# A change to a kernel

A Trainium2 kernel in raw Bass. Each change is traced through the code before it is run; then its result is given, and at the end why.

## The inputs

The reference program's inputs, by name, type and shape:

~~~text
x: float32 [64, 64, 1024]
cond_128: float32 [64, 128]
fside_S_0: float32 [64]
L0_cond_W0: float32 [128, 128]
L0_cond_b0: float32 [128]
L0_cond_W1: float32 [128, 128]
L0_cond_b1: float32 [128]
L0_cond_W2: float32 [128, 8]
L0_cond_b2: float32 [8]
L0_cond_weight: float32 [8, 64, 64, 1]
L0_cond_bias_k: float32 [8, 64]
L0_ffn_weight: float32 [1024, 1024]
L0_ffn_bias: float32 [1024]
L1_cond_weight: float32 [64, 16, 9]
L1_cond_c_weight: float32 [64, 128]
L1_ffn_W_q: int32 [1024, 1024]
L1_ffn_scale: float16 [1024, 8]
L1_ffn_zero: float16 [1024, 8]
L1_ffn_bias: float16 [1024]
~~~

## The kernel

This version passes the check below. Parts that the changes do not touch are left out, as marked.

~~~python
import concourse.bass as bass
from concourse import mybir
from contextlib import ExitStack
def adaln_ffn_kernel(nc, x, cond, fside, cw0, cb0, cw1, cb1, cw2, cb2, cwk, cbk,
                     f0w, f0b, convw, ctxw, f1q, f1s, f1z, f1b, out):
    fp32, bf16, fp16 = mybir.dt.float32, mybir.dt.bfloat16, mybir.dt.float16
    i32, i16 = mybir.dt.int32, mybir.dt.int16
    ALU, ACT, AX = mybir.AluOpType, mybir.ActivationFunctionType, mybir.AxisListType
    B, C, L = x.shape
    P = 128
    T = B * C // P
    NB = P // C
    K = cwk.shape[0]
    D = cond.shape[1]
    CG, TAPS = convw.shape[1], convw.shape[2]
    G = C // CG
    R8 = P // CG
    S = L // R8
    PAD = TAPS // 2
    KT = L // P
    NG = f1s.shape[1]
    H = 512
    BG = NB * G
    SW = S + 2
    FP8_MAX, FP8_STEP = 448.0, 2.0 ** 20
    FP8_LEAST = 1.5 * 2.0 ** -6 * FP8_STEP
    assert (T, KT, R8, S, BG, D, L) == (32, 8, 8, 128, 8, P, 2 * H)
    x_t = x.rearrange("(t b) c l -> t (b c) l", b=NB)
    out_t = out.rearrange("(t b) c l -> t (b c) l", b=NB)
    ctx = ExitStack()
    with ctx:
        def sb(name, shape, dt):
# ... lines 33 to 39 stand in the diff
        f1T = sb("f1T", [P, KT, L], fp16)
        work = sb("work", [P, 9232], fp32)
        fixed = sb("fixed", [P, L], fp32)
        small = sb("small", [P, L], fp16)
        taps16 = sb("taps16", [P, 2, 2, G, R8, CG], fp16)
        consts = sb("consts", [P, 176], fp32)
        ident = sb("ident", [P, P], fp32)
        stat = sb("stat", [P, 48], fp32)
        def slot(n, k=1):
            return Y[:, n * L:(n + k) * L]
        def slot_dyn(t):
            return Y[:, bass.ds(t * L, L)]
        def mix_src(m, par, b):
            return pair[m][par * C:(par + 1) * C, :].rearrange("p (j t b) -> p b t j", t=T, b=NB)[:, b]
        def mix_dst(m, par, b):
            o = b * C + 32 * m + par
            return mixw[b * C:(b + 1) * C, :, o:o + 31:2]
        def held(eng, value):
            return value if isinstance(value, int) else eng.snap(value)
        def w0c(r):
            return fixed[:, (r % 2) * H:(r % 2 + 1) * H].bitcast(bf16)
        def w1i(n):
            return (slot(16 + n) if n < 5 else work[:, (n * L):(n + 1) * L]).bitcast(i32)
        def w1c(n):
            at = (8 * L, 7 * L, W0_SLOT, W0_SLOT, W0_SLOT + 1, 8 * L, 5 * L, 6 * L)[n]
            words = slot(at)[:, n % 2 * H:(n % 2 + 1) * H] if 2 <= n < 5 else work[:, at:at + H]
            return words.bitcast(fp16)
# ... lines 67 to 80 stand in the diff
        wz = [work[:, 4096 + n * H:4096 + (n + 1) * H].bitcast(bf16) for n in range(2)]
        mw0, mw1 = mlp[:, 0:128], mlp[:, 128:256]
        emb, ctw = mlp[0:B, 256:384], mlp[:, 384:512]
        embT, ctwT = mlp[:, 512:576], mlp[:, 576:704]
        h0T, h1T = mlp[:, 704:768], mlp[:, 768:832]
        mw2 = mlp[:, 832:840]
        att = mlp[0:B, 840:848]
        attT = mlp[0:K, 848:912]
        rowb = mlp[0:1, 976:984]
        mb0, mb1 = (f0T[0:1, R8 - 2, n * 2 * P:(n + 1) * 2 * P].bitcast(fp32) for n in range(2))
        ex = mlp[0:B, 986:994]
        fcol = mlp[:, 994:995]
        convraw = work[:, 9088:9088 + CG * TAPS].rearrange("p (c k) -> p c k", c=CG)
        mbk2 = f0T[0:K, R8 - 1, 0:2 * P].bitcast(fp32)
        zs = small[:, 7 * P:8 * P]
        zero_of = lambda n: zs[:, n:KT * NG:KT]
        scale_of = lambda n: zs[:, KT * NG + n:2 * KT * NG:KT]
        zst = f0T[0:KT, 4:6, :].bitcast(fp16)
        expo = [work[:, n * H:(n + 1) * H].bitcast(bf16) for n in range(2)]
        qn = [work[:, L + n * H:L + (n + 1) * H].bitcast(bf16) for n in range(2)]
        qT = [work[:, 2 * L + n * H:2 * L + (n + 1) * H].bitcast(bf16).rearrange("p (k m) -> p k m", k=KT)
              for n in range(2)]
        wsum = work[:, 3 * L:4 * L]
        o = 4 * L
        split = work[:, o:o + R8 * SW].bitcast(fp16).rearrange("p (r s e) -> p r s e", r=R8, e=2)
        o += R8 * SW
        convin = work[:, o:o + BG * SW].bitcast(fp16).rearrange("p (g s e) -> p g s e", g=BG, e=2)
        o += BG * SW
        y1s = [work[:, o + n * L:o + (n + 1) * L].bitcast(fp16).rearrange("p (e k m) -> p e k m", e=2, k=KT)
               for n in range(2)]
        NS = 3 * TAPS
        NC = NS + 2
        shifted = work[0:NC, o:o + L]
        b1_row = work[0:1, o + L:o + L + H].bitcast(fp16)
        b1_wide = fixed[0:1, :]
        assert o + 2 * L <= 8704
        ctxcol = consts[:, 0:T]
        window = consts[:, 32:32 + 2 * R8]
# ... lines 119 to 121 left out
        tapsum, tapsum2 = tapcols[:, 0:NS:3], tapcols[:, 1:NS:3]
        combT = work[0:NC, 8704:8704 + 2 * P]
# ... lines 124 to 128 left out
        part_max, w_part = stat[:, 40:41], stat[:, 33:34]
        w_rows = stat[:, 20:20 + R8]
        x_inv, w_inv = stat[:, 36:37], stat[:, 37:38]
        x_mul, w_mul = stat[:, 38:39], stat[:, 39:40]
        acc_neg = stat[:, 42:43]
        x_wide = consts[:, 80:81]
        nmax, rsum, rinv = stat[0:B, 43:44], stat[0:B, 44:45], stat[0:B, 45:46]
        gelu_probe = stat[:, 41:42]
        w_all, x_all = stat[0:1, 46:47], stat[0:1, 47:48]
        ones = work[0:1, 8960:8960 + P]
        ident_b = small[:, 0:P].bitcast(bf16)
# ... lines 140 to 146 stand in the diff
        ld_x = [sem(f"ld_x{n}") for n in range(T)]
        ones_made = sem("ones_made")
        ident_zero = sem("ident_zero")
        mixw_zero = sem("mixw_zero")
        taps_zero = sem("taps_zero")
        window_zero = sem("window_zero")
        windowp_ones = sem("windowp_ones")
        agg_done = sem("agg_done")
        qT_in = [sem(f"qT_in{n}") for n in range(2)]
        ident_made = sem("ident_made")
        ident_cast = sem("ident_cast")
# ... lines 158 to 164 stand in the diff
        mix_mm = sem("mix_mm")
        mix_even = sem("mix_even")
        mix_odd = sem("mix_odd")
        zs_mm = sem("zs_mm")
        zs_ev = sem("zs_ev")
        w1_less = sem("w1_less")
        first_v = sem("first_v")
        first_wide = sem("first_wide")
        first_bits = sem("first_bits")
# ... lines 174 to 180 stand in the diff
        w_step = sem("w_step")
        w0v = sem("w0v")
        w0q = sem("w0q")
        w1d = sem("w1d")
        wT_mm = sem("wT_mm")
        wT_ev = sem("wT_ev")
        mixed = sem("mixed")
        mixed_ev = sem("mixed_ev")
        mixed_red = sem("mixed_red")
# ... lines 190 to 192 left out
        tapsum_red = sem("tapsum_red")
        tapcols_made = sem("tapcols_made")
# ... lines 195 to 211 left out
        hi_done = sem("hi_done")
        lo_done = sem("lo_done")
        split_out = sem("split_out")
        split_in = sem("split_in")
        conv_done = sem("conv_done")
        yhi_done = sem("yhi_done")
        ylo_done = sem("ylo_done")
        seeded = sem("seeded")
# ... lines 220 to 227 stand in the diff
                turn_order.append(("w0", turns0[t]))
            if t in turns1:
                turn_order.append(("w1", turns1[t]))
        def turn_at(kind, n):
            return turn_order.index((kind, n))
        block = ctx.enter_context(nc.Block())
        @block.sync
        def _(sp):
            row = lambda a: a.rearrange("(a n) -> a n", a=1)
            f0_rows = f0w.rearrange("(r s) l -> s r l", r=R8)
            def load_mixing(t):
                sp.dma_start(slot(t), x_t[t]).then_inc(ld_x[t], 16)
            def load_w0(r):
                sp.dma_start(w0f[:, r, :], f0_rows[:, r, :]).then_inc(ld_w0[r], 16)
            def load_w1(n):
                sp.dma_start(w1i(n), f1q[n * P:(n + 1) * P, :]).then_inc(ld_f1[n], 16)
# ... lines 244 to 280 stand in the diff
            load_mixing(23)
            for r in range(R8):
                sp.wait_ge(w0q, r + 1)
                if r < 2:
                    sp.wait_ge(wT_mm, turn_at("w1", 3 + r) + 1)
                load_mixing(W0_SLOT + r)
            def load_x(t, n):
                sp.dma_start(slot_dyn(t), x_t[t]).then_inc(ld_x2[n], 16)
# ... lines 289 to 333 left out
            for h in range(2):
                sp.wait_ge(res_done, 2 * T - 1 + h)
                sp.dma_start(out_t[T - 1, :, h * H:(h + 1) * H], slot(T - 1)[:, h * H:(h + 1) * H])\
                    .then_inc(stored, 16)
            sp.wait_ge(stored, 16 * (T + 1))
        @block.gpsimd
        def _(pool):
            nc.gpsimd.memset(ident[:, :], 0.0).then_inc(ident_zero, 1)
            nc.gpsimd.memset(ones, 1.0).then_inc(ones_made, 1)
# ... lines 343 to 349 stand in the diff
            nc.gpsimd.memset(tapcols[:, NC + 2:NC + 3], 1.0).then_inc(tapcols_made, 1)
            nc.gpsimd.memset(window, 0.0).then_inc(window_zero, 1)
# ... lines 352 to 371 stand in the diff
                pool.wait_ge(zs_ev, 1)
                pool.wait_ge(w1_less, n + 1)
                nc.gpsimd.tensor_tensor(grp(w1c(n)), grp(w1c(n)), wide(scale_of(n)), ALU.mult).then_inc(w1d, 1)
            def round_w0(r):
                if r >= 2:
# ... lines 377 to 397 stand in the diff
            pool.wait_ge(w0q, R8)
            pool.wait_ge(wT_mm, turn_at("w1", 6) + 1)
            nc.gpsimd.memset(split[:, 0:4, S:SW, :], 0.0).then_inc(pads, 1)
            nc.gpsimd.memset(split[:, 4:8, 0:1, :], 0.0).then_inc(pads, 1)
            nc.gpsimd.memset(split[:, 4:8, S + 1:SW, :], 0.0).then_inc(pads, 1)
            pool.wait_ge(wT_mm, 2 * KT)
            pool.wait_ge(ld["b1"], 16)
            nc.gpsimd.tensor_copy(b1_wide, b1_row).then_inc(b1_cast, 1)
            pool.dma_start(shifted[NS:NS + 1, :], row(f0b)).then_inc(ld["b0"], 16)
            pool.wait_ge(b1_cast, 1)
            pool.dma_start(shifted[NS + 1:NC, :], b1_wide).then_inc(ld["b0"], 16)
        @block.scalar
        def _(act):
            act.dma_start(wkf, cwk.rearrange("k (c o) i a -> (k c) (o i a)", c=KC)).then_inc(ld["wk"], 16)
            row = lambda a: a.rearrange("(a n) -> a n", a=1)
            act.dma_start(mw1, cw1).then_inc(ld["mw1"], 16)
            act.dma_start(mb1, row(cb1)).then_inc(ld["mw1"], 16)
            act.dma_start(mw2, cw2).then_inc(ld["mw2"], 16)
            act.dma_start(rowb, row(cb2)).then_inc(ld["mw2"], 16)
            act.wait_ge(ident_made, 1)
            nc.scalar.activation(gelu_probe, ident[:, 0:1], ACT.Gelu).then_inc(ident_cast, 1)
            act.wait_ge(mlp_mm, 1)
# ... lines 420 to 427 stand in the diff
            nc.scalar.activation(h1T, ps[2][:, 0:B], ACT.Gelu).then_inc(mlp_ev, 1)
            act.wait_ge(mlp_ev, 4)
            nc.scalar.activation(ex, ps[3][0:B, 0:K], ACT.Exp, bias=nmax, accum_out=rsum).then_inc(mlp_ev, 1)
            act.wait_ge(attp_mm, 1)
# ... lines 432 to 437 stand in the diff
                for b in range(NB):
                    ev = nc.scalar.copy(mix_dst(m, 0, b), mix_src(m, 0, b))
                ev.then_inc(mix_even, 1)
            cols = lambda a, r: a[r, 0:B].rearrange("p (t b) -> p b t", b=NB)
            act.wait_ge(mlp_mm, 6)
            for b in range(NB):
                r = slice(b * C, (b + 1) * C)
                nc.scalar.copy(aggcol[r, :], ps[6][r, 320:384].rearrange("p (t b) -> p b t", b=NB)[:, b])\
                    .then_inc(agg_done, 1)
            def keep_mixed(t):
                act.wait_ge(mixed, t + 1)
                nc.scalar.activation(slot(t), pair[t % 2][:, :], ACT.Identity, bias=aggcol[:, t:t + 1])\
                    .then_inc(mixed_ev, 1)
            def keep_turned(dst, dt, at):
                act.wait_ge(wT_mm, at + 1)
                pb = ps[4 + at % 2][:, :].bitcast(dt).rearrange("p (k q) -> p k q", k=KT)
                nc.scalar.copy(dst, pb).then_inc(wT_ev, 1)
            def keep_w0(r):
                keep_turned(f0T[:, :, r * P:(r + 1) * P], bf16, turn_at("w0", r))
            def keep_w1(n):
                keep_turned(f1T[:, :, n * P:(n + 1) * P], fp16, turn_at("w1", n))
            def scale_w0(r):
                if r >= 2:
                    act.wait_ge(w0q, r - 1)
                nc.scalar.activation(wz[r % 2], w0f[:, r, :], ACT.Copy, scale=w_mul).then_inc(w0v, 1)
# ... lines 463 to 469 left out
            def first_scaled(t):
                for h in range(2):
                    c = slice(h * H, (h + 1) * H)
# ... lines 473 to 475 left out
                    nc.scalar.activation(slot(t)[:, c], slot(t)[:, c], ACT.Copy, scale=x_mul).then_inc(first_v, 1)
            def keep_first_q(t, h):
                pb = ps[4 + h][:, 0:H // 2].bitcast(bf16).rearrange("p (k m) -> p k m", k=KT // 2)
# ... lines 479 to 481 left out
                nc.scalar.copy(qT[t % 2][:, 4 * h:4 * h + 4, :], pb).then_inc(qT_in[t % 2], 8)
            def hi(t):
# ... lines 484 to 486 left out
                for h in range(2):
                    if h == 0:
                        act.wait_ge(split_out, 16 * t)
                    r = slice(4 * h, 4 * h + 4)
                    nc.scalar.copy(split[:, r, h:h + S, 0], v[:, r, :]).then_inc(hi_done, 1)
            def yhi(t, n):
                for b in range(NB):
                    act.wait_ge(conv_done, 2 * t + b + 1)
                    nc.scalar.copy(y1s[n][:, 0, :, b * C:(b + 1) * C].rearrange("p r (g a) -> p g r a", g=G),
                                   ps[4 + b][:, :].rearrange("p (g r a) -> p g r a", g=G, r=R8)).then_inc(yhi_done, 1)
            def keep_sums(h):
                act.wait_ge(shifted_mm, h + 1)
                nc.scalar.copy(shifted[0:NS, h * H:(h + 1) * H], ps[h][0:NS, :]).then_inc(shifted_ev, 1)
            def keep_fixed(h):
                c = slice(h * H, (h + 1) * H)
                act.wait_ge(fixed_mm, h + 1)
                nc.scalar.copy(fixed[:, c], ps[2 + h][:, :]).then_inc(fixed_ev, 1)
                act.wait_ge(wsum_mm, h + 1)
                nc.scalar.copy(wsum[:, c], ps[6 + h][:, :]).then_inc(fixed_ev, 1)
            act.wait_ge(zs_mm, 1)
            nc.scalar.copy(zs, ps[5][:, 0:P // 2].bitcast(fp16)).then_inc(zs_ev, 1)
# ... lines 508 to 518 stand in the diff
                    keep_w1(turns1[t])
                if t == 12:
                    act.wait_ge(mlp_mm, 7)
# ... lines 522 to 528 stand in the diff
                            .then_inc(ctx_done, 1)
                if t == 18:
                    act.wait_ge(tapsum_mm, 1)
                    nc.scalar.copy(combT, ps[7][0:NC, H - 2 * P:H]).then_inc(tapsum_made, 1)
            keep_sums(0)
            first_scaled(0)
            first_scaled(1)
            keep_first_q(0, 0)
            keep_sums(1)
# ... lines 538 to 561 left out
        def round_offset(dve, src, z, mul, step, n0):
# ... lines 563 to 567 left out
            nc.vector.scalar_tensor_tensor(out=src, in0=src, scalar=mul, in1=z, op0=ALU.mult, op1=ALU.add)\
                .then_inc(step, 1)
        @block.vector
        def _(dve):
            dve.wait_ge(ld["wk"], 16)
            nc.vector.tensor_copy(wkp[:, 0, :], wkf).then_inc(wk_parts, 1)
            dve.wait_ge(wk_parts, 1)
            nc.vector.tensor_tensor(wkr, wkf, wkp[:, 0, :], ALU.subtract).then_inc(wk_parts, 1)
            dve.wait_ge(wk_parts, 2)
            nc.vector.tensor_copy(wkp[:, 1, :], wkr).then_inc(wk_parts, 1)
            dve.wait_ge(wk_parts, 3)
            nc.vector.tensor_tensor(wkp[:, 2, :], wkr, wkp[:, 1, :], ALU.subtract).then_inc(wk_parts, 1)
            def largest_w0(r):
# ... lines 581 to 590 stand in the diff
            nc.vector.tensor_scalar(att, ex, rinv, None, ALU.mult).then_inc(mlp_ev, 1)
            thrice = lambda a: a.unsqueeze(1).to_broadcast([B, 3, K])
            dve.wait_ge(mlp_ev, 7)
            nc.vector.tensor_copy(attp[:, 0], thrice(att)).then_inc(att_parts, 1)
            dve.wait_ge(att_parts, 1)
            nc.vector.tensor_tensor(attr, att, attp[:, 0, 0, :], ALU.subtract).then_inc(att_parts, 1)
            dve.wait_ge(att_parts, 2)
            nc.vector.tensor_copy(attp[:, 1], thrice(attr)).then_inc(att_parts, 1)
            dve.wait_ge(att_parts, 3)
            nc.vector.tensor_tensor(attp[:, 2], thrice(attr), attp[:, 1], ALU.subtract).then_inc(att_parts, 1)
# ... lines 601 to 605 left out
            def place_odd(m):
                dve.wait_ge(mix_mm, m + 1)
                for b in range(NB):
                    ev = nc.vector.tensor_copy(mix_dst(m, 1, b), mix_src(m, 1, b))
                ev.then_inc(mix_odd, 1)
            def largest_mixed(n):
                t, k = groups[n]
                dve.wait_ge(mixed_ev, t + k)
                nc.vector.tensor_reduce(stat[:, n:n + 1], slot(t, k), AX.X, ALU.max,
                                        apply_absolute_value=True).then_inc(mixed_red, 1)
            def less_w1(n):
                dve.wait_ge(zs_ev, 1)
                dve.wait_ge(ld_f1[n], 16)
                if 2 <= n < 5:
                    dve.wait_ge(w0q, n // 4 + 1)
                if n == 5:
                    dve.wait_ge(wT_mm, turn_at("w1", 0) + 1)
                if n >= 6:
                    dve.wait_ge(w1_less, n)
# ... lines 625 to 636 stand in the diff
            largest_mixed(0)
            dve.wait_ge(w_pe, 1)
            nc.vector.tensor_reduce(w_all, ps[7][0:1, 0:P], AX.X, ALU.max).then_inc(w_red, 1)
            dve.wait_ge(w_pe, 2)
            scales(w_inv, w_mul, ps[7][:, 128:129], w_step)
# ... lines 642 to 656 stand in the diff
            nc.vector.tensor_reduce(part_max, amax_t, AX.X, ALU.max).then_inc(mixed_red, 1)
            dve.wait_ge(x_pe, 1)
            nc.vector.tensor_reduce(x_all, ps[7][0:1, 0:P], AX.X, ALU.max).then_inc(mixed_red, 1)
            dve.wait_ge(x_pe, 2)
            scales(x_inv, x_mul, ps[7][:, 128:129], x_step)
            def first_widen(t):
                for h in range(2):
                    c = slice(h * H, (h + 1) * H)
                    if t == 2:
                        dve.wait_ge(first_q, 2)
                    if t == 0:
                        nc.vector.tensor_scalar(expo[0][:, c], slot(0)[:, c], x_mul, FP8_STEP, ALU.mult, ALU.mult)\
                            .then_inc(first_wide, 1)
                    else:
                        dve.wait_ge(first_v, 2 * t + h + 1)
                        nc.vector.tensor_scalar(expo[t % 2][:, c], slot(t)[:, c], FP8_STEP, None, ALU.mult)\
# ... lines 673 to 678 left out
            def first_quantise(t):
                for h in range(2):
                    c = slice(h * H, (h + 1) * H)
                    z, v = expo[t % 2][:, c], slot(t)[:, c]
                    dve.wait_ge(first_bits, 2 * t + h + 1)
                    dve.wait_ge(first_v, 2 * t + h + 1)
                    nc.vector.scalar_tensor_tensor(out=v, in0=z, scalar=FP8_LEAST, in1=v, op0=ALU.max, op1=ALU.add)\
# ... lines 686 to 689 left out
                    nc.vector.scalar_tensor_tensor(out=qn[t % 2][:, c], in0=z, scalar=FP8_LEAST, in1=v, op0=ALU.max,
                                                   op1=ALU.subtract).then_inc(first_q, 1)
            def offset(t, n):
# ... lines 693 to 697 left out
                nc.vector.scalar_tensor_tensor(out=slot_dyn(t), in0=expo[n], scalar=FP8_LEAST, in1=slot_dyn(t),
                                               op0=ALU.max, op1=ALU.add).then_inc(q_step, 1)
            def quantise(t, n, ge):
                dve.wait_ge(qT_in[n], ge)
                dve.wait_ge(q_step, 2 * t - 4)
                nc.vector.scalar_tensor_tensor(out=qn[n], in0=expo[n], scalar=FP8_LEAST, in1=slot_dyn(t), op0=ALU.max,
                                               op1=ALU.subtract).then_inc(q_done, 1)
            def residual0(t, n, ge):
                dve.wait_ge(ld_x2[n], ge)
                for h in range(2):
                    dve.wait_ge(f0_done, 2 * t + h + 1)
                    v = Y[:, bass.ds(t * L + h * H, H)]
                    nc.vector.scalar_tensor_tensor(out=v, in0=ps[h][:, :], scalar=acc_neg, in1=v, op0=ALU.mult,
                                                   op1=ALU.add).then_inc(x1_done, 1)
            def lo(t):
                v = slot_dyn(t).rearrange("p (s r) -> p r s", r=R8)
                for h in range(2):
                    dve.wait_ge(hi_done, 2 * t + h + 1)
                    r = slice(4 * h, 4 * h + 4)
                    s = slice(h, h + S)
                    nc.vector.tensor_tensor(split[:, r, s, 1], v[:, r, :], split[:, r, s, 0], ALU.subtract)\
                        .then_inc(lo_done, 1)
            def ylo(t, n):
                for b in range(NB):
                    dve.wait_ge(yhi_done, 2 * t + b + 1)
                    part = lambda e: y1s[n][:, e, :, b * C:(b + 1) * C].rearrange("p r (g a) -> p g r a", g=G)
                    nc.vector.tensor_tensor(part(1), ps[4 + b][:, :].rearrange("p (g r a) -> p g r a", g=G, r=R8),
                                            part(0), ALU.subtract).then_inc(ylo_done, 1)
            def residual1(t, h):
                dve.wait_ge(f1_done, 2 * t + h + 1)
                v = Y[:, bass.ds(t * L + h * H, H)]
                nc.vector.tensor_tensor(v, ps[2 + h][:, :], v, ALU.add).then_inc(res_done, 1)
            def seed(t, h, first=False):
                if not first:
                    dve.wait_ge(res_done, 2 * t - 1 + h)
                c = slice(h * H, (h + 1) * H)
                nc.vector.scalar_tensor_tensor(out=ps[2 + h][:, :], in0=wsum[:, c], scalar=ctxcol[:, bass.ds(t, 1)],
                                               in1=fixed[:, c], op0=ALU.mult, op1=ALU.add).then_inc(seeded, 1)
# ... lines 736 to 787 left out
        def _(pe):
            mm = nc.tensor.matmul
            pe.wait_ge(ident_made, 1)
            pe.wait_ge(ld["emb"], 16)
            nc.tensor.transpose(ps[0][:, 0:B], emb, ident[0:B, 0:B]).then_inc(mlp_mm, 1)
            pe.wait_ge(ld["mw0"], 32)
            pe.wait_ge(ones_made, 1)
            mm(ps[1][:, 0:B], mb0, ones[0:1, 0:B], start=True, stop=False)
            pe.wait_ge(mlp_ev, 1)
            mm(ps[1][:, 0:B], mw0, embT, start=False, stop=True).then_inc(mlp_mm, 1)
            pe.wait_ge(ld["mw1"], 32)
            mm(ps[2][:, 0:B], mb1, ones[0:1, 0:B], start=True, stop=False)
            pe.wait_ge(mlp_ev, 2)
            mm(ps[2][:, 0:B], mw1, h0T, start=False, stop=True).then_inc(mlp_mm, 1)
            pe.wait_ge(ld["mw2"], 32)
# ... lines 803 to 815 stand in the diff
                    o2 = 8 * q + j
                    last = mm(ps[q][:, j * B:(j + 1) * B], wkp9[:, o2 * 2 * C:(o2 + 1) * 2 * C],
                              attpT, start=True, stop=True)
                if q % 2:
                    last.then_inc(mix_mm, 1)
            pe.wait_ge(ld["mbk"], 32)
            pe.wait_ge(mlp_ev, 8)
            mm(ps[6][:, 320:384], mbk2, attT, start=True, stop=True).then_inc(mlp_mm, 1)
            def mixed_tile(t):
                pe.wait_ge(ld_x[t], 16)
                if t >= 2:
                    pe.wait_ge(mixed_ev, t - 1)
                for h in range(2):
                    last = mm(ps[2 * (t % 2) + h][:, :], mixw[:, t, :], slot(t)[:, h * H:(h + 1) * H],
                              start=True, stop=True)
                last.then_inc(mixed, 1)
            def turned(at, dt, src, idt):
# ... lines 833 to 837 left out
                for k in range(KT):
                    last = nc.tensor.transpose(pb[:, k * P:(k + 1) * P], src(k), idt)
                last.then_inc(wT_mm, 1)
            def turned0(r):
                pe.wait_ge(w0q, r + 1)
                turned(turn_at("w0", r), bf16, lambda k: w0c(r)[:, k * P:(k + 1) * P], ident_b)
            def turned1(n):
                pe.wait_ge(w1d, n + 1)
# ... lines 846 to 851 stand in the diff
                    last = nc.tensor.transpose(ps[5][:, 0:P // 2].bitcast(fp16)[:, o8:o8 + KT],
                                               zst[:, z, g::NG], ident_h[0:KT, 0:KT])
# ... lines 854 to 868 stand in the diff
                if t == 13:
                    pe.wait_ge(mlp_ev, 9)
                    mm(ps[6][:, 0:B], ctwT, embT, start=True, stop=True).then_inc(mlp_mm, 1)
                if t == 17:
                    pe.wait_ge(w_step, 2)
                    pe.wait_ge(tapsum_red, 2)
                    for k in range(2):
                        last = nc.tensor.transpose(ps[7][0:NC, H - (2 - k) * P:H - (1 - k) * P],
                                                   tapcols[:, k * NC:(k + 1) * NC], ident[:, :])
                    last.then_inc(tapsum_mm, 1)
                if t in turns0:
                    turned0(turns0[t])
                if t in turns1:
                    turned1(turns1[t])
            def turned_first_q(t):
                for h in range(2):
# ... lines 885 to 888 left out
                    for k in range(4):
                        at = (4 * h + k) * P
                        last = nc.tensor.transpose(pb[:, k * P:(k + 1) * P], qn[t % 2][:, at:at + P], ident_b)
                    last.then_inc(q_turned, 1)
            def first_ffn0(t, n, before):
                for kh in range(2):
                    pe.wait_ge(qT_in[n], before + 8 * kh + 8)
                    for h in range(2):
# ... lines 897 to 901 left out
                        for k in range(4 * kh, 4 * kh + 4):
                            last = mm(ps[h][:, :], qT[n][:, k, :], f0T[:, k, h * H:(h + 1) * H],
                                      start=(k == 0), stop=(k == KT - 1))
                        if kh:
                            last.then_inc(f0_done, 1)
            def ffn0(t, n, ge):
                pe.wait_ge(qT_in[n], ge)
                for h in range(2):
                    pe.wait_ge(x1_done, 2 * t - 1 + h)
                    for k in range(KT):
                        last = mm(ps[h][:, :], qT[n][:, k, :], f0T[:, k, h * H:(h + 1) * H],
                                  start=(k == 0), stop=(k == KT - 1))
                    last.then_inc(f0_done, 1)
            def conv(t, first=False):
                pe.wait_ge(split_in, 16 * t + 16)
                for b in range(NB):
                    if not first:
                        pe.wait_ge(ylo_done, 2 * t - 1 + b)
                    for g in range(G):
                        parts = [(xp, wp, h) for xp, wp in ((0, 0), (0, 1), (1, 0)) for h in range(2)]
                        for j, (xp, wp, h) in enumerate(parts):
                            last = mm(ps[4 + b][:, g * P:(g + 1) * P], convin[:, b * G + g, h:h + S, xp],
                                      taps16[:, wp, h, g].rearrange("p r a -> p (r a)"),
                                      start=(j == 0), stop=(j == len(parts) - 1))
                    last.then_inc(conv_done, 1)
            def ffn1(t, n, h):
                pe.wait_ge(ylo_done, 2 * t + 2)
                pe.wait_ge(seeded, 2 * t + 1 + h)
                for e in range(2):
                    for k in range(KT):
                        last = mm(ps[2 + h][:, :], y1s[n][:, e, k, :], f1T[:, k, h * H:(h + 1) * H],
                                  start=False, stop=(e == 1 and k == KT - 1), skip_group_check=True)
                last.then_inc(f1_done, 1)
            def weight_sums(h):
                c = slice(h * H, (h + 1) * H)
                for k in range(KT):
                    last = mm(ps[h][0:NS, :], windowc[:, 3 * (R8 - 1 - k):3 * (R8 - 1 - k) + NS], f1T[:, k, c],
                              start=(k == 0), stop=(k == KT - 1))
                last.then_inc(shifted_mm, 1)
            def fixed_parts(h):
                c = slice(h * H, (h + 1) * H)
                pe.wait_ge(shifted_ev, h + 1)
                mm(ps[2 + h][:, :], combT[:, 0:P], shifted[:, c], start=True, stop=True).then_inc(fixed_mm, 1)
                mm(ps[6 + h][:, :], combT[:, P:2 * P], shifted[:, c], start=True, stop=True).then_inc(wsum_mm, 1)
            pe.wait_ge(wT_ev, 2 * KT)
# ... lines 947 to 951 left out
            nc.tensor.transpose(ps[7][0:1, 0:P], part_max, ident[:, :]).then_inc(x_pe, 1)
            pe.wait_ge(mixed_red, NGRP + 2)
            mm(ps[7][:, 128:129], ones, x_all, start=True, stop=True).then_inc(x_pe, 1)
            weight_sums(1)
            pe.wait_ge(tapsum_made, 1)
            pe.wait_ge(ld["b0"], 32)
            pe.wait_ge(mixed_ev, T)
            fixed_parts(0)
            turned_first_q(0)
            first_ffn0(0, 0, 0)
            turned_first_q(1)
# ... lines 963 to 969 stand in the diff
            def step(t, n, ge, first=False):
                if not first:
                    ffn0(t, n, ge)
                ffn1(t - 2, n, 0)
                conv(t - 1)
                ffn1(t - 2, n, 1)
            step(2, 0, 32, True)
            step(3, 1, 32)
# ... lines 978 to 988 left out
def kernel(**inputs):
# ... lines 990 to 995 left out
    for name in _INS:
        a = _np.ascontiguousarray(inputs[name])
        arrays[f"in_{name}_dram"] = a
        args.append(nc.dram_tensor(f"in_{name}_dram", a.shape, _mybir.dt.from_np(a.dtype), kind="ExternalInput").ap())
    out = nc.dram_tensor("out_dram", inputs['x'].shape, _mybir.dt.float32, kind="ExternalOutput").ap()
    adaln_ffn_kernel(nc, *args, out)
    return _run(nc, [arrays], core_ids=[0]).results[0]["out_dram"]
~~~

## The check

Each version is built for the chip and then run in the instruction-level simulator with its race detector on. The run must end, and the outputs must be finite and agree with the reference within bounds. A version can fail by a data race, a semaphore race, a deadlock, NaN or inf, wrong values, a read of memory that it has not written, or a refusal by the build. The simulator fills memory that was never written with NaN and refuses most reads of bytes that still belong to an earlier tile.

## Change 1, to the kernel above

~~~diff
--- before.py
+++ after.py
@@ -33,7 +33,6 @@
             return ctx.enter_context(nc.sbuf_tensor(name, shape, dt))
         def sem(name):
             return ctx.enter_context(nc.semaphore(name))
-        wkp_d = nc.dram_tensor("mixing_kernel_parts", (3, K, C * C), bf16, kind="Internal").ap()
         split_d = nc.dram_tensor("split_rows", (2, P, R8 * SW * 2), fp16, kind="Internal").ap()
         Y = sb("Y", [P, T * L], fp32)
         f0T = sb("f0T", [P, KT, L], bf16)
@@ -67,14 +66,15 @@
         mixw = work[:, 0:T * P].rearrange("p (t m) -> p t m", t=T)
         KP = 9 * K
         wkp9 = Y[0:KP, 20 * L:22 * L].bitcast(bf16)
-        KC = P // K
+        KC = C // K
         KF = C * C // KC
-        wkf, wkr = slot(19)[:, 0:KF], slot(19)[:, KF:2 * KF]
-        wkp = slot(19)[:, 2 * KF:2 * KF + 3 * KF // 2].bitcast(bf16).rearrange("p (e f) -> p e f", e=3)
+        wkf, wkr = (work[0:K * KC, 5 * L + n * KF:5 * L + (n + 1) * KF] for n in range(2))
+        wkp = work[0:K * KC, 6 * L:6 * L + 3 * KF // 2].bitcast(bf16).rearrange("p (e f) -> p e f", e=3)
         attp = slot(19)[0:B, 896:932].bitcast(bf16).rearrange("p (i e k) -> p i e k", i=3, e=3)
         attr = slot(19)[0:B, 960:960 + K]
         attpT = slot(19)[0:KP, 968:1000].bitcast(bf16)
-        tapsf = slot(22).rearrange("p (o w) -> p o w", w=2 * R8)
+        wide_taps = f0T[:, 0, 0:CG * R8 * 4].bitcast(fp32).rearrange("p (c j) -> p c j", c=CG)
+        taps_rows = slot(22).rearrange("p (w c r) -> p w c r", w=R8, c=CG)
         mlp = slot(23)
         W0_SLOT = 24
         w0f = slot(W0_SLOT, 8).rearrange("p (r l) -> p r l", r=R8)
@@ -140,7 +140,9 @@
         ident_h = small[:, P:2 * P]
         pair = [ctx.enter_context(nc.psum_tensor(f"pair{n}", [P, 2 * H], fp32)) for n in range(4)]
         ps = [pair[n // 2][:, (n % 2) * H:(n % 2 + 1) * H] for n in range(8)]
-        ld = {n: sem("ld_" + n) for n in ("emb", "mw0", "mw1", "mw2", "ctw", "mbk", "wk", "wkp", "zs", "taps", "b0", "b1",
+        def turned_taps(h):
+            return pair[2][:, :].rearrange("p (r h g a) -> p h g r a", r=R8, h=2, g=G)[:, h]
+        ld = {n: sem("ld_" + n) for n in ("emb", "mw0", "mw1", "mw2", "ctw", "mbk", "wk", "wkp", "fcol", "zs", "b0", "b1",
                                           "convw", "window")}
         ld_w0 = [sem(f"ld_w0_{n}") for n in range(R8)]
         ld_f1 = [sem(f"ld_f1_{n}") for n in range(KT)]
@@ -158,7 +160,10 @@
         mlp_mm = sem("mlp_mm")
         mlp_ev = sem("mlp_ev")
         wk_parts = sem("wk_parts")
-        wk_out = sem("wk_out")
+        taps_made = sem("taps_made")
+        taps_mm = sem("taps_mm")
+        taps_hi = sem("taps_hi")
+        taps_lo = sem("taps_lo")
         att_parts = sem("att_parts")
         attp_mm = sem("attp_mm")
         attp_ev = sem("attp_ev")
@@ -174,7 +179,6 @@
         first_sum = sem("first_sum")
         first_q = sem("first_q")
         q_turned = sem("q_turned")
-        taps_split = sem("taps_split")
         w_red = sem("w_red")
         w_chain = sem("w_chain")
         w_pe = sem("w_pe")
@@ -220,8 +224,8 @@
         f1_done = sem("f1_done")
         res_done = sem("res_done")
         stored = sem("stored")
-        turns0 = {3 * r + 5: r for r in range(R8)}
-        turns1 = {3 * n + 7: n for n in range(KT)}
+        turns0 = {3 * r + 8: r for r in range(R8)}
+        turns1 = {3 * n + 10: n for n in range(KT)}
         turn_order = []
         for t in range(T):
             if t in turns0:
@@ -244,37 +248,43 @@
             sp.dma_start(emb, cond).then_inc(ld["emb"], 16)
             sp.dma_start(mw0, cw0).then_inc(ld["mw0"], 16)
             sp.dma_start(mb0, row(cb0)).then_inc(ld["mw0"], 16)
+            for r in range(2):
+                load_w0(r)
+            for e in range(3):
+                sp.wait_ge(wk_parts, (1, 3, 4)[e])
+                for i in range(3):
+                    o = (3 * i + e) * K
+                    sp.dma_start(wkp9[o:o + K, :], wkp[:, e, :]).then_inc(ld["wkp"], 16)
             for b in range(NB):
                 sp.dma_start(mbk2[:, b * C:(b + 1) * C], cbk).then_inc(ld["mbk"], 16)
-            for r in range(2):
-                load_w0(r)
+            load_w0(2)
             for z, src in enumerate((f1z, f1s)):
                 sp.dma_start(zst[:, z, :], src.rearrange("(n p) g -> n (p g)", p=P)).then_inc(ld["zs"], 16)
-            for r in range(2, 6):
+            load_w0(3)
+            load_mixing(0)
+            for r in range(4, R8):
                 load_w0(r)
-            load_mixing(0)
-            for r in range(6, R8):
-                load_w0(r)
+                if r % 2:
+                    load_mixing(r // 2 - 1)
             for n in range(7):
                 for t in range(2 * n + 1, 2 * n + 3):
-                    load_mixing(t)
+                    if t > 2:
+                        load_mixing(t)
                 if n == 3:
                     sp.wait_ge(mix_mm, 2)
                 load_w1(n)
                 if n in (1, 2):
                     r = slice((n - 1) * C, n * C)
                     sp.dma_start(ctw[r, :], ctxw).then_inc(ld["ctw"], 16)
-                    sp.dma_start(convraw[r], convw).then_inc(ld["convw"], 16)
-                    sp.dma_start(fcol[r, :], fside.rearrange("(p a) -> p a", a=1)).then_inc(ld["convw"], 16)
+                    sp.dma_start(fcol[r, :], fside.rearrange("(p a) -> p a", a=1)).then_inc(ld["fcol"], 16)
             load_mixing(15)
             for t in range(16, 21):
                 sp.wait_ge(w1_less, t - 15)
                 load_mixing(t)
-                if t == 17:
-                    sp.wait_ge(wT_mm, turn_at("w1", 1) + 1)
-                    load_w1(7)
+            sp.wait_ge(wT_mm, turn_at("w1", 1) + 1)
+            load_w1(7)
             load_mixing(21)
-            sp.wait_ge(taps_split, 4)
+            sp.wait_ge(taps_mm, 1)
             load_mixing(22)
             sp.wait_ge(ctx_done, 2)
             sp.wait_ge(agg_done, 2)
@@ -343,7 +353,9 @@
             pool.wait_ge(ident_zero, 1)
             nc.gpsimd.affine_select(out=ident[:, :], in_=ident[:, :], compare_op=ALU.not_equal, fill=1.0, base=0,
                                     pattern=[[-1, P]], channel_multiplier=1).then_inc(ident_made, 1)
-            nc.gpsimd.memset(tapsf, 0.0).then_inc(taps_zero, 1)
+            for b in range(NB):
+                pool.dma_start(convraw[b * C:(b + 1) * C], convw).then_inc(ld["convw"], 16)
+            nc.gpsimd.memset(wide_taps, 0.0).then_inc(taps_zero, 1)
             nc.gpsimd.memset(tapcols, 0.0).then_inc(tapcols_made, 1)
             pool.wait_ge(tapcols_made, 1)
             nc.gpsimd.memset(tapcols[:, NS:NC], 1.0).then_inc(tapcols_made, 1)
@@ -352,20 +364,6 @@
             nc.gpsimd.memset(windowp[:, 2], 1.0).then_inc(windowp_ones, 1)
             pool.wait_ge(wk_parts, 4)
             nc.gpsimd.memset(mixw, 0.0).then_inc(mixw_zero, 1)
-            pool.wait_ge(wk_out, 16)
-            for i in range(3):
-                pool.dma_start(wkp9[i * 3 * K:(i + 1) * 3 * K, :], wkp_d.rearrange("e k f -> (e k) f"))\
-                    .then_inc(ld["wkp"], 16)
-            pool.wait_ge(taps_zero, 1)
-            for r in range(R8):
-                q = (r + PAD) % R8
-                pool.dma_start(tapsf[r::R8, :, R8 - 1 - q:R8 - 1 - q + TAPS],
-                               convw.rearrange("o c k -> c o k")).then_inc(ld["taps"], 16)
-            win_src = f0b.rearrange("(s r) -> s r", r=R8)
-            pool.wait_ge(window_zero, 1)
-            pool.dma_start(window[:, PAD:PAD + R8], win_src).then_inc(ld["window"], 16)
-            pool.dma_start(window[1:P, 0:PAD], win_src[0:P - 1, R8 - PAD:R8]).then_inc(ld["window"], 16)
-            pool.dma_start(window[0:P - 1, PAD + R8:], win_src[1:P, 0:PAD]).then_inc(ld["window"], 16)
             grp = lambda a: a.rearrange("p (g k) -> p g k", g=NG)
             wide = lambda a: a.unsqueeze(2).to_broadcast([P, NG, L // NG])
             def times_w1(n):
@@ -377,21 +375,19 @@
                     pool.wait_ge(wT_mm, turn_at("w0", r - 2) + 1)
                 pool.wait_ge(w_chain, 3 * r + 3)
                 nc.gpsimd.tensor_tensor(w0c(r), w0f[:, r, :], wz[r % 2], ALU.subtract).then_inc(w0q, 1)
-            pool.wait_ge(ld["taps"], 16 * R8)
-            tv = tapsf.rearrange("p (g a) (h r) -> p h g r a", g=G, h=2)
-            for h in range(2):
-                nc.gpsimd.tensor_copy(taps16[:, 0, h], tv[:, h]).then_inc(taps_split, 1)
-            for h in range(2):
-                pool.wait_ge(taps_split, h + 1)
-                nc.gpsimd.tensor_tensor(taps16[:, 1, h], tv[:, h], taps16[:, 0, h], ALU.subtract)\
-                    .then_inc(taps_split, 1)
+            win_src = f0b.rearrange("(s r) -> s r", r=R8)
+            for r in range(R8):
+                round_w0(r)
+                times_w1(r)
+                if r == 0:
+                    pool.wait_ge(window_zero, 1)
+                    pool.dma_start(window[:, PAD:PAD + R8], win_src).then_inc(ld["window"], 16)
+                    pool.dma_start(window[1:P, 0:PAD], win_src[0:P - 1, R8 - PAD:R8]).then_inc(ld["window"], 16)
+                    pool.dma_start(window[0:P - 1, PAD + R8:], win_src[1:P, 0:PAD]).then_inc(ld["window"], 16)
             pool.wait_ge(ld["window"], 48)
             nc.gpsimd.tensor_copy(windowp[:, 0], window).then_inc(window_parts, 1)
             pool.wait_ge(window_parts, 1)
             nc.gpsimd.tensor_tensor(windowp[:, 1], window, windowp[:, 0], ALU.subtract).then_inc(window_parts, 1)
-            for r in range(R8):
-                round_w0(r)
-                times_w1(r)
             row = lambda a: a.rearrange("(a n) -> a n", a=1)
             pool.wait_ge(w1_less, KT)
             pool.dma_start(b1_row, row(f1b)).then_inc(ld["b1"], 16)
@@ -420,8 +416,6 @@
             nc.scalar.copy(embT, ps[0][:, 0:B]).then_inc(mlp_ev, 1)
             nc.scalar.copy(ident_b, ident[:, :]).then_inc(ident_cast, 1)
             nc.scalar.copy(ident_h, ident[:, :]).then_inc(ident_cast, 1)
-            act.wait_ge(wk_parts, 4)
-            act.dma_start(wkp_d.rearrange("e k (c f) -> (k c) e f", c=KC), wkp).then_inc(wk_out, 16)
             act.wait_ge(mlp_mm, 2)
             nc.scalar.activation(h0T, ps[1][:, 0:B], ACT.Gelu).then_inc(mlp_ev, 1)
             act.wait_ge(mlp_mm, 3)
@@ -432,6 +426,9 @@
             nc.scalar.copy(attpT, ps[1][:, :].bitcast(bf16)[0:KP, 0:B]).then_inc(attp_ev, 1)
             act.wait_ge(mlp_mm, 5)
             nc.scalar.copy(attT, ps[6][0:K, 256:320]).then_inc(mlp_ev, 1)
+            for h in range(2):
+                act.wait_ge(taps_mm, 1)
+                nc.scalar.copy(taps16[:, 0, h], turned_taps(h)).then_inc(taps_hi, 1)
             act.wait_ge(mixw_zero, 1)
             for m in range(2):
                 act.wait_ge(mix_mm, m + 1)
@@ -508,11 +505,11 @@
             act.wait_ge(agg_done, 2)
             for t in range(T):
                 keep_mixed(t)
-                if t == 1:
+                if t == 4:
                     act.wait_ge(w_step, 2)
                     scale_w0(0)
-                elif t % 3 == 2 and t <= 20:
-                    scale_w0(t // 3 + 1)
+                elif t % 3 == 2 and 5 <= t <= 23:
+                    scale_w0(t // 3)
                 if t in turns0:
                     keep_w0(turns0[t])
                 if t in turns1:
@@ -522,7 +519,7 @@
                     nc.scalar.copy(ctwT, ps[6][:, P:2 * P]).then_inc(mlp_ev, 1)
                 if t == 14:
                     act.wait_ge(mlp_mm, 8)
-                    act.wait_ge(ld["convw"], 64)
+                    act.wait_ge(ld["fcol"], 32)
                     for b in range(NB):
                         r = slice(b * C, (b + 1) * C)
                         nc.scalar.activation(ctxcol[r, :], cols(ps[6], r)[:, b], ACT.Identity, bias=fcol[r, :])\
@@ -581,10 +578,22 @@
                 dve.wait_ge(ld_w0[r], 16)
                 nc.vector.tensor_reduce(w_rows[:, r:r + 1], w0f[:, r, :], AX.X, ALU.max,
                                         apply_absolute_value=True).then_inc(w_red, 1)
-            for r in range(2):
-                largest_w0(r)
+            dve.wait_ge(ld["convw"], 32)
+            dve.wait_ge(taps_zero, 1)
+            for b in range(NB):
+                r = slice(b * C, (b + 1) * C)
+                nc.vector.tensor_copy(wide_taps[r, :, (1 - b) * 7:(1 - b) * 7 + R8], convraw[r, :, b:b + R8])\
+                    .then_inc(taps_made, 1)
+            dve.wait_ge(taps_made, 2)
+            for q in range(2):
+                for w in range(R8):
+                    o = w + 4 * (1 - q)
+                    ev = nc.vector.tensor_copy(taps_rows[:, w, :, 4 * q:4 * q + 4], wide_taps[:, :, o:o + 4])
+                ev.then_inc(taps_made, 1)
+            largest_w0(0)
             dve.wait_ge(mlp_mm, 4)
             nc.vector.tensor_reduce(nmax, ps[3][0:B, 0:K], AX.X, ALU.max, negate=True).then_inc(mlp_ev, 1)
+            largest_w0(1)
             dve.wait_ge(mlp_ev, 5)
             nc.vector.reciprocal(rinv, rsum).then_inc(mlp_ev, 1)
             dve.wait_ge(mlp_ev, 6)
@@ -625,12 +634,19 @@
                 grp = lambda a: a.rearrange("p (g k) -> p g k", g=NG)
                 zero = zero_of(n).unsqueeze(2).to_broadcast([P, NG, L // NG])
                 nc.vector.tensor_tensor(grp(w1c(n)), grp(w1i(n)), zero, ALU.subtract).then_inc(w1_less, 1)
-            for r in range(2, 4):
-                largest_w0(r)
+            dve.wait_ge(tapcols_made, 3)
+            for part in (tapsum, tapsum2):
+                nc.vector.tensor_reduce(part, convraw.rearrange("p c k -> p k c"), AX.X, ALU.add)\
+                    .then_inc(tapsum_red, 1)
+            largest_w0(2)
+            for h in range(2):
+                dve.wait_ge(taps_hi, h + 1)
+                nc.vector.tensor_tensor(taps16[:, 1, h], turned_taps(h), taps16[:, 0, h], ALU.subtract)\
+                    .then_inc(taps_lo, 1)
             dve.wait_ge(mixw_zero, 1)
             for m in range(2):
                 place_odd(m)
-            for r in range(4, R8):
+            for r in range(3, R8):
                 largest_w0(r)
             dve.wait_ge(w_red, R8)
             nc.vector.tensor_reduce(w_part, w_rows, AX.X, ALU.max).then_inc(w_red, 1)
@@ -642,15 +658,9 @@
             for r in range(R8):
                 dve.wait_ge(w0v, r + 1)
                 round_offset(dve, w0f[:, r, :], wz[r % 2], w_mul, w_chain, 3 * r)
+                less_w1(r)
                 largest_mixed(2 * r + 1)
                 largest_mixed(2 * r + 2)
-                less_w1(r)
-                if r == 4:
-                    dve.wait_ge(ld["convw"], 64)
-                    dve.wait_ge(tapcols_made, 3)
-                    for part in (tapsum, tapsum2):
-                        nc.vector.tensor_reduce(part, convraw.rearrange("p c k -> p k c"), AX.X, ALU.add)\
-                            .then_inc(tapsum_red, 1)
             for n in range(2 * R8 + 1, NGRP):
                 largest_mixed(n)
             dve.wait_ge(mixed_red, NGRP)
@@ -803,13 +813,18 @@
             mm(ps[3][0:B, 0:K], ones[0:1, 0:B], rowb, start=True, stop=False)
             pe.wait_ge(mlp_ev, 3)
             mm(ps[3][0:B, 0:K], h1T, mw2, start=False, stop=True).then_inc(mlp_mm, 1)
+            pe.wait_ge(taps_made, 4)
+            for w in range(R8):
+                last = nc.tensor.transpose(pair[2][:, w * P:(w + 1) * P], taps_rows[:, w].rearrange("p c r -> p (c r)"),
+                                           ident[:, :])
+            last.then_inc(taps_mm, 1)
             pe.wait_ge(ident_cast, 2)
             pe.wait_ge(att_parts, 4)
             nc.tensor.transpose(ps[1][:, :].bitcast(bf16)[0:KP, 0:B], attp.rearrange("p i e k -> p (i e k)"),
                                 ident_b[0:B, 0:B]).then_inc(attp_mm, 1)
             pe.wait_ge(mlp_ev, 7)
             nc.tensor.transpose(ps[6][0:K, 256:320], att, ident[0:B, 0:B]).then_inc(mlp_mm, 1)
-            pe.wait_ge(ld["wkp"], 48)
+            pe.wait_ge(ld["wkp"], 144)
             pe.wait_ge(attp_ev, 1)
             for q in range(4):
                 for j in range(8):
@@ -846,6 +861,7 @@
                 turned(turn_at("w1", n), fp16, lambda k: w1c(n)[:, bass.ds(R8 - 1 - k, S, R8)], ident_h)
             pe.wait_ge(ident_cast, 3)
             pe.wait_ge(ld["zs"], 32)
+            pe.wait_ge(taps_lo, 2)
             for z in range(2):
                 for g in range(NG):
                     o8 = (z * NG + g) * KT
@@ -854,15 +870,14 @@
             last.then_inc(zs_mm, 1)
             pe.wait_ge(mix_even, 2)
             pe.wait_ge(mix_odd, 2)
-            mixed_tile(0)
-            mixed_tile(1)
-            pe.wait_ge(w_red, R8 + 1)
-            nc.tensor.transpose(ps[7][0:1, 0:P], w_part, ident[:, :]).then_inc(w_pe, 1)
-            mixed_tile(2)
-            pe.wait_ge(w_red, R8 + 2)
-            mm(ps[7][:, 128:129], ones, w_all, start=True, stop=True).then_inc(w_pe, 1)
-            for t in range(3, T):
+            for t in range(T):
                 mixed_tile(t)
+                if t == 3:
+                    pe.wait_ge(w_red, R8 + 1)
+                    nc.tensor.transpose(ps[7][0:1, 0:P], w_part, ident[:, :]).then_inc(w_pe, 1)
+                if t == 4:
+                    pe.wait_ge(w_red, R8 + 2)
+                    mm(ps[7][:, 128:129], ones, w_all, start=True, stop=True).then_inc(w_pe, 1)
                 if t == 11:
                     pe.wait_ge(ld["ctw"], 32)
                     nc.tensor.transpose(ps[6][:, P:2 * P], ctw, ident[:, :]).then_inc(mlp_mm, 1)
@@ -963,7 +978,7 @@
             first_ffn0(1, 1, 0)
             fixed_parts(1)
             turned_first_q(2)
-            pe.wait_ge(taps_split, 4)
+            pe.wait_ge(taps_lo, 2)
             pe.wait_ge(qT_in[0], 32)
             conv(0, True)
             first_ffn0(2, 0, 16)
~~~

### Trace

1. The hunks, in order.
- Names: `wkp_d` goes. `KC` changes from 16 to 8, and `wkf`, `wkr`, `wkp` move from slot 19 to `work[0:64, 5120:6912]`. `wide_taps` lies in `f0T[:,0]`, `taps_rows` in slot 22.
- PSUM and semaphores: `turned_taps` views `pair[2]` (ps4, ps5). `taps_made`, `taps_mm`, `taps_hi`, `taps_lo`, `fcol` replace `wk_out`, `taps_split`, `taps`.
- Turns start at t = 8 and 10.
- SP: nine SBUF-to-SBUF copies into `wkp9`; loads reordered; `load_w1(7)` after tile 20.
- Pool: `convraw` loads and `wide_taps` memset early; tap and `wkp9` DMAs gone; window work later.
- ACT: two tap copies; `scale_w0` at t = 4, 5, 8, ..., 23.
- DVE: builds taps, subtracts the low parts, moves `tapsum` and `less_w1`.
- PE: eight tap transposes; the w_pe work moves to t = 3 and 4; new waits on `taps_lo`.

2. Sizes. The layout gives C = 64, NB = 2, K = 8, CG = 16, G = 4, and `convraw` in 9088:9232 gives TAPS = 9. KF = 4096/8 = 512. `wkf` is 5120:5632, `wkr` 5632:6144, `wkp` 6144:6912. The `mixw` memset covers 0:4096 and `wz` covers 4096:5120, so neither touches them.

3. Does `wkp9` receive the right rows? `wkf` row k*8+c holds columns c*512 onward of k. The copy `wkp9[o:o+K, :]` from `wkp[:, e, :]` is [8,4096] from [64,512], 32768 elements each, and row-major order agrees. Both patterns step partitions in dim 0 only. o = (3i+e)*8 matches `attp` as (i e k). Whether the builder accepts unequal shapes with equal counts is not shown; nothing printed refuses it. Waits (1, 3, 4) follow the DVE increments: part 0 at 1, part 1 at 3, part 2 at 4. Nine copies give 144, PE's wait.

4. Who overwrites these bytes? `load_w1(5)` writes 5120:6144 and `load_w1(6)` writes 6144:7168. Both follow SP's `wait_ge(mix_mm, 2)` at n = 3. PE reaches that increment after `ld["wkp"]` is 144, so every copy has read `wkp` by then. Slots 19 and 20 are reloaded behind the same wait.

5. Are the tap values right? The old form gives taps16[(c,r),h,g,w,a] = conv[o, c, 8h+w-7+q], q = (r+4)%8. The new row is partition b*64+o, and its transpose lands at column w*128+b*64+o, which `"p (r h g a)"` reads as r=w, h=b, o=(g a). For r = i the slice starts at w+4, so the index is w+4+i = w+q. For r = 4+i it starts at w, so it is w+i = w+q. For b = 0, position j holds tap j-7: `convraw[..., 0:8]` at 7:15, with largest j = 14, hence tap 7. For b = 1, position j holds tap j+1: `convraw[..., 1:9]` at 0:8. The rest is zero. The formulas agree at both ends.

6. Write order for the taps. The DMAs give `ld["convw"]` 32; the memset gives `taps_zero`; DVE waits for both. Two copies raise `taps_made` to 2, DVE waits, and sixteen copies fill all of slot 22 and raise it to 4. PE waits for 4. `wide_taps` occupies f0T[:,0,0:512]; `zst` is in rows 4:6, `mb0`/`mb1` in row 6, `mbk2` in row 7. Its first overwrite, `keep_w0(0)` at t = 8, follows ACT's `wait_ge(taps_mm, 1)`, so DVE's reads are past. Slot 22 is reloaded after `taps_mm` too.

7. PSUM users of ps4 and ps5. PE writes them, then ACT copies h = 0 and h = 1, and DVE subtracts h after `wait_ge(taps_hi, h + 1)`. The next writer is the zs transpose in ps5, behind `wait_ge(taps_lo, 2)`; the `turned` calls come later still. No write is unordered.

8. Can ACT and DVE read one bank together? Column w*128+h*64 puts both halves in both banks. After `taps_hi` = 1, DVE may read h = 0 while ACT reads h = 1, and no semaphore separates the two reads. The Trainium skill's page "PSUM — Partial Sum Buffer" counts read against read in one bank and quadrant as a collision. This pair stays open by order. By time, ACT issues both copies back to back, while DVE first runs two `tapsum` reductions and `largest_w0(2)`, which also needs its DMA. No bytes are written there, so values and ordinary race rules are unharmed; whether the detector objects to two reads is not settled by printed lines.

9. Does the front end deadlock? DVE builds taps needing only Pool and DMA. `largest_w0(0)` needs a load SP issues before its wk waits. PE reaches `mlp_mm` 4 before `taps_made`. ACT's copies need `taps_mm`, already passed when `mlp_mm` is 5. DVE's `taps_hi` wait follows its att work. It closes.

10. The w scale. PE at t = 3 needs `w_red` 9, then at t = 4 needs 10. DVE runs all eight `largest_w0` (0, 1, 2, 3..7), `w_part`, and `largest_mixed(0)`. `groups` is left out, but the old order needed group 0 within the first few tiles. ACT waits for `w_step` 2 only after tile 4, whose `mixed` precedes PE's w_pe 2. It closes.

11. Turns. `scale_w0(0)` at t = 4 leads `turned0(0)` at 8. `scale_w0(2)` at 8 needs `w0q` 1, independent of that turn. Middle: `scale_w0(4)` at 14 needs `w0q` 3, whose `round_w0(2)` needs turn 0 from t = 8. Last: `scale_w0(7)` at 23 needs `w0q` 6, and `round_w0(5)` needs turn 3 from t = 17; w1 turn 7 is t = 31, inside T. `less_w1(r)` now precedes two reductions while its turn comes three tiles later, which only loosens the group bound.

12. SP loads. Tile 0 is explicit, tiles 1 and 2 come at r = 5 and 7, and `t > 2` skips the repeat; 3..14 follow once each. Tile 20 needs `w1_less` 5, where `less_w1(4)` follows ACT t = 14. `load_w1(7)` needs w1 turn 1 at t = 13. Tile 24 needs w1 turn 3 at t = 19, tile 25 needs turn 4 at t = 22. All precede use.

13. Remaining moves. `fcol` gets 2*16 = 32, ACT's wait. `tapsum` waits `tapcols_made` 3, the third memset, and `convraw` was waited for earlier by DVE. The window DMAs follow `window_zero`, and `ld["window"]` 48 guards `windowp`. Conv waits `taps_lo` 2, which implies `taps_hi` 2. The placement of `tapcols` is left out.

14. Weighing. Tap indices, counts, overwrites and turns all close. The riskiest new access is the pair of reads of `pair[2]`; `pe.wait_ge(taps_lo, 2)` closes the write side, while read beside read is only a possible collision. The unequal shapes of the `wkp9` copies are the second risk. A pass is the likelier forecast.

Verdict before the run: it passes the check (chance of passing: 66 in 100).

### Result

The version failed with a data race.

~~~text
PsumBankConflict: PSUM bank conflict (core 0): DVE READ(pair2) and the earlier Activation READ(pair2) both use PSUM bank 4, partitions 0-31, and nothing orders them: the earlier instruction is Activation instruction #16 and engine DVE is only synchronized with Activation instructions through #15.
Prior Instruction I-429 : ACT TensorCopy wait:S[taps_mm]>=1 out=[dt.float16@taps16_set+512:[[2048, 128], [1, 512]]] in=[dt.float32@pair2_set+64:[[1024, 128], [16, 4], [128, 8], [1, 16]]]  update:S[taps_hi]++1
Current Instruction I-787 : DVE TensorTensor wait:S[taps_hi]>=1 out=[dt.float16@taps16_set+1024:[[2048, 128], [1, 512]]] in=[dt.float32@pair2_set:[[1024, 128], [16, 4], [128, 8], [1, 16]], dt.float16@taps16_set:[[2048, 128], [1, 512]]] op=AluOpType.subtract  update:S[taps_lo]++1
~~~

## Trying a fix

Step 8 already found this fault: DVE's first low-part subtraction (I-787, `turned_taps(0)`) starts at `taps_hi` 1. ACT's second copy, I-429 (input offset +64, `turned_taps(1)`), also uses bank 4 of `pair2`. DVE must wait for both copies.

~~~diff
--- before.py
+++ after.py
@@ -641,5 +641,5 @@
             largest_w0(2)
             for h in range(2):
-                dve.wait_ge(taps_hi, h + 1)
+                dve.wait_ge(taps_hi, 2)
                 nc.vector.tensor_tensor(taps16[:, 1, h], turned_taps(h), taps16[:, 0, h], ALU.subtract)\
                     .then_inc(taps_lo, 1)
~~~

With `taps_hi` at 2, both ACT reads of `pair[2]` are complete before either DVE read. ACT raises both counts without needing DVE's subtractions, so the wait adds no cycle, and `taps_lo` still holds back PE's next write to `ps[5]`. The remaining risk is a second fault hidden by this one, such as a later load or one resting on left-out lines; the printed orders close, so a pass is likely. Chance of passing: 85 in 100.

The patched version passed the check.

The run confirms that waiting for `taps_hi` 2 before both subtractions clears the reported pair and that no other fault follows in the check; the patched version was not run on a chip. The patch cures the fault and keeps the change. It gives up DVE's h = 0 read beside ACT's h = 1 copy. "DVE must wait for both copies" holds for this split by `h`; splitting the `turned_taps` view by bank could keep a part-by-part wait.

## Why change 1 failed

The deciding rule is on the Trainium skill's page "PSUM — Partial Sum Buffer": two engines on one bank and quadrant collide, reads against reads included. Before the change Pool both copied and subtracted the taps, from slot 22 in SBUF, so no PSUM bank was shared.

A chip is at risk too: by that page, overlapping reads raise `PSUM_COLLISION` and mostly return wrong data. Whether these two would overlap in time is not run.

The trace in hindsight. Step 8 found the exact pair and the rule, stating that "no semaphore separates the two reads", then let it go. It set the order question aside for a guess at time: two `tapsum` reductions and `largest_w0(2)` come first on DVE. Those delay DVE but wait on nothing that follows ACT's second copy, so they order nothing.

Its claim that "values and ordinary race rules are unharmed" is false. The page it cited says colliding readers mostly get wrong data, and the run reported the unordered pair of reads under the result of a data race.

Step 7 closed only on writes. Step 14 called the pair "only a possible collision" and forecast a pass, though an unordered pair is what a race detector reports. The view in `turned_taps`, the two `taps_hi` increments and the wait `h + 1` were all printed.

The second risk, the unequal shapes of the `wkp9` copies in step 3, was not what failed: the patched version keeps those copies and passes.

To carry over. When one engine drains PSUM in parts and another follows part by part on a counter, check that no part the follower reads shares a bank and quadrant with a part the first engine may still be reading, or make the follower wait for the parts that share one, since reads of one bank and quadrant by two engines need an order as much as a write does. Instructions queued before a read are not that order; a wait is.
